# A change to a kernel

A Trainium2 kernel in raw Bass. Each change is traced through the code before it is run; then its result is given, and at the end why.

## The kernel

This version passes the check below. Parts that the changes do not touch are left out, as marked.

~~~python
from contextlib import ExitStack
import concourse.bass as bass
from concourse import mybir
P = 128
F32, F16 = mybir.dt.float32, mybir.dt.float16
I32, U32 = mybir.dt.int32, mybir.dt.uint32
ALU = mybir.AluOpType
ACT = mybir.ActivationFunctionType
AX = mybir.AxisListType
ENG = mybir.EngineType
ds = bass.ds
W_SCALE = 64.0
Y_SCALE = 16.0
INV_SCALE = 16384.0
EPS = 1e-5
FAR = 1.0e6
def ceil_div(a, b):
    return -(-a // b)
def wait_from_first(eng, sem, value):
    if not (isinstance(value, int) and value <= 0):
        eng.wait_ge(sem, value)
def build(nc, a, out):
    N, D = a["x"].shape
    E = a["src"].shape[0]
    R = a["L0_gnn_W"].shape[0]
    NX = a["L0_ffn_Wr"].shape[1]
    H = a["L0_ffn_W1"].shape[2]
    NT = ceil_div(N, P)
    LAST = N - (NT - 1) * P
    ET = ceil_div(E, P)
    EC = ceil_div(ET, P)
    KC = D // P
    HC = H // P
    UNROLL = 8
    COUNT_STEPS = ceil_div(ET + NT - 1, NT)
    GROUPS = ceil_div(ET + NT - 1, UNROLL)
    PAIRS = GROUPS * UNROLL
    PW = max(COUNT_STEPS * NT, PAIRS + UNROLL)
    PW = ceil_div(PW, UNROLL) * UNROLL
    DUMMY = NT
    ST = (2 * N) // P + NX
    assert PW <= 512 and ST % 2 == 0 and KC == 2 and NT % 2 == 1 and D == 256
    x, src, dst, typ = a["x"], a["src"], a["dst"], a["edge_type_8"]
    y_table = nc.dram_tensor("y_table", (NT * P * R, 2 * D), F16).ap()
    xn_table = nc.dram_tensor("xn_table", (NT * P, D), F32).ap()
    with ExitStack() as whole:
        def sem(name):
            return whole.enter_context(nc.semaphore(name))
        def sb(name, shape, dt, ctx=whole):
            return ctx.enter_context(nc.sbuf_tensor(name, shape, dt))
        def ps(name, ctx, shape=(P, 512), dt=F32):
            return ctx.enter_context(nc.psum_tensor(name, list(shape), dt))
# ... lines 53 to 65 left out
        def link(dve, ins):
            done_steps[0] += 1
            ins.then_inc(steps, 1)
            dve.wait_ge(steps, done_steps[0])
# ... lines 70 to 82 left out
        with ExitStack() as to2:
# ... lines 84 to 89 left out
            with ExitStack() as s1:
# ... lines 91 to 138 left out
                FULL_C = E // (P * P)
                FULL_T = E // P - FULL_C * P
                TAIL = E - (E // P) * P
                with nc.Block() as block:
                    @block.sync
                    def _(sp):
                        sp.wait_ge(pads_set, 4)
                        for t, i in ((dst_i, dst), (src_i, src), (typ_i, typ)):
                            sp.dma_start(t[:, 0:FULL_C, :], i[0:FULL_C * P * P].rearrange(
                                "(c p e) -> p c e", c=FULL_C, p=P)).then_inc(edges_loaded, 16)
                            sp.dma_start(t[0:FULL_T, FULL_C, :], i[FULL_C * P * P:(E // P) * P].rearrange(
                                "(p e) -> p e", e=P)).then_inc(edges_loaded, 16)
                            sp.dma_start(t[FULL_T:FULL_T + 1, FULL_C, 0:TAIL], i[(E // P) * P:E].rearrange(
                                "(p e) -> p e", p=1)).then_inc(edges_loaded, 16)
                        sp.dma_start(xs[:, 0:NT - 1, :], x[0:(NT - 1) * P, :].rearrange(
                            "(t p) d -> p t d", p=P)).then_inc(x_loaded, 16)
                        sp.dma_start(xs[0:LAST, NT - 1, :], x[(NT - 1) * P:N, :]).then_inc(x_loaded, 16)
                        for c in range(KC):
                            sp.dma_start(wg32[:, c, 0:R, :], a["L0_gnn_W"][:, c * P:(c + 1) * P, :].rearrange(
                                "r k o -> k r o")).then_inc(wg_loaded, 16)
                            sp.dma_start(wg32[:, c, R, :], a["L0_gnn_W_root"][c * P:(c + 1) * P, :]
                                         ).then_inc(wg_loaded, 16)
                    @block.scalar
                    def _(act):
                        GB = KC * NX
                        act.dma_start(raw[0:GB, :], a["L0_ffn_ln_g"].rearrange("e (c k) -> (e c) k", k=P)
                                      ).then_inc(params_loaded, 16)
                        act.dma_start(raw[GB:2 * GB, :], a["L0_ffn_ln_b"].rearrange("e (c k) -> (e c) k", k=P)
                                      ).then_inc(params_loaded, 16)
                        act.dma_start(raw[2 * GB:, :], a["L0_ffn_b1"].rearrange("e (c k) -> (e c) k", k=P)
                                      ).then_inc(params_loaded, 16)
                        act.dma_start(bias_row[:], a["L0_gnn_bias"].partition_broadcast(P)).then_inc(rows_loaded, 16)
                        act.dma_start(br_row[:], a["L0_ffn_br"].partition_broadcast(P)).then_inc(rows_loaded, 16)
                        act.dma_start(wr[:], a["L0_ffn_Wr"].rearrange("(c k) e -> k c e", k=P)
                                      ).then_inc(rows_loaded, 16)
                        act.wait_ge(wg_loaded, 16 * 2 * KC)
                        for c in range(KC):
                            nc.scalar.activation(wgh[:, c, :], wg32[:, c, :, :].rearrange("p r o -> p (r o)"),
                                                 ACT.Copy, scale=W_SCALE).then_inc(wgh_ready, 1)
                        act.wait_ge(var_ready, 1)
                        nc.scalar.activation(std[:], var_eps[:], ACT.Sqrt).then_inc(root_ready, 1)
                        act.wait_ge(shift_ready, 1)
                        for t in range(NT):
                            nc.scalar.activation(xs[:, t, :], xs[:, t, :], ACT.Identity, bias=shift[:, t:t + 1],
                                                 scale=rstd[:, t:t + 1])
                    @block.gpsimd
                    def _(pool):
                        pool.memset(dst_i[:, EC - 1, :], -1).then_inc(pads_set, 1)
                        pool.memset(src_i[:, EC - 1, :], 0).then_inc(pads_set, 1)
                        pool.memset(typ_i[:, EC - 1, :], 0).then_inc(pads_set, 1)
                        pool.memset(xs[:, NT - 1, :], 0.0).then_inc(pads_set, 1)
                        pool.memset(zeros_h[:], 0.0)
                        pool.memset(ones[:], 1.0).then_inc(ident_base, 1)
                        imp = dict(allow_small_or_imprecise_dtypes=True)
                        pool.iota(iota_row[:], [[1, P]], base=0, channel_multiplier=0, **imp).then_inc(consts_ready, 1)
                        pool.iota(iota_h[:], [[1, P]], base=0, channel_multiplier=0, **imp).then_inc(consts_ready, 1)
                        pool.iota(iota_col[:], [[P, NT]], base=0, channel_multiplier=1, **imp).then_inc(consts_ready, 1)
                        pool.iota(iota_pair[:], [[1, PW]], base=0, channel_multiplier=0, **imp).then_inc(consts_ready, 1)
                        pool.iota(iota_rel[:], [[1, R]], base=0, channel_multiplier=0, **imp).then_inc(consts_ready, 1)
                        pool.iota(tile_no[:], [[P, EC]], base=0, channel_multiplier=1, **imp).then_inc(consts_ready, 1)
                        pool.wait_ge(ident_base, 1)
                        pool.affine_select(out=ident[:], in_=ones[:], compare_op=ALU.is_equal, fill=0.0,
                                           base=0, pattern=[[-1, P]], channel_multiplier=1).then_inc(consts_ready, 1)
                        pool.affine_select(out=ident_h[:], in_=ones[:], compare_op=ALU.is_equal, fill=0.0,
                                           base=0, pattern=[[-1, P]], channel_multiplier=1).then_inc(consts_ready, 1)
                        pool.affine_select(out=lower[:], in_=ones[:], compare_op=ALU.is_gt, fill=0.0,
                                           base=0, pattern=[[1, P]], channel_multiplier=-1).then_inc(consts_ready, 1)
                    @block.vector
                    def _(dve):
                        V = nc.vector
# ... lines 209 to 267 left out
                    def _(pe):
                        pe.wait_ge(consts_ready, 9)
                        pe.wait_ge(params_loaded, 48)
                        nr = raw.shape[0]
                        pe.transpose(p_par[:, 0:nr], raw[:], ident[0:nr, 0:nr]).then_inc(par_turned, 1)
                        pe.wait_ge(spans_ready, 1)
                        pe.matmul(p_prefix[:, 0:EC], lower[:], span[:], start=True, stop=True)
                        pe.matmul(p_total[:, 0:EC], ones[:], span[:], start=True, stop=True).then_inc(prefix_ready, 1)
                        pe.wait_ge(hot_ready, EC)
                        for t, p in ((off_f, p_off), (dst_f, p_dst), (seg_f, p_seg), (typ_f, p_typ)):
                            for c in range(EC):
                                mm = pe.matmul(p[:, 0:PW], t[:, c, :], pair_hot[:, c, :],
                                               start=(c == 0), stop=(c == EC - 1))
                            mm.then_inc(pair_cols_ready, 1)
            with ExitStack() as s2:
                CS, NY = COUNT_STEPS, R * D // 512
# ... lines 284 to 313 left out
                with nc.Block() as block:
# ... lines 315 to 354 left out
                    def _(act):
                        def split_hi(t, par):
                            wait_from_first(act, turned, t - 1)
                            nc.scalar.activation(parts[:, par, 0, :], tile_of(xs, t), ACT.Copy).then_inc(hi_split, 1)
                        def keep_turned(t, par):
                            act.wait_ge(turned, t + 1)
                            wait_from_first(act, root_made, t - 1)
                            nc.scalar.activation(xt[:, par, :], p_turn[:, 0:2 * KC * P], ACT.Copy).then_inc(xt_ready, 1)
                        def tick(t, half, par):
                            if is_tile(t + 2):
                                split_hi(t + 2, par)
                            if is_tile(t + 1):
                                keep_turned(t + 1, 1 - par)
                            wait_from_first(act, counts_made, t - 1)
                            nc.scalar.activation(rel_now[:, par, :, :], rel_hot[:, ds(t * CS, CS), :], ACT.Copy
                                                 ).then_inc(rels_set, 1)
                            wait_from_first(act, y_stored[par], 16 * half)
                            for q in range(NY):
                                act.wait_ge(y_made, NY * t + (q + 1))
                                nc.scalar.activation(ystage[:, par, 2 * q:2 * q + 2, 0, :],
                                                     p_y[q][:, :].rearrange("p (r d) -> p r d", d=D),
                                                     ACT.Copy, scale=Y_SCALE / W_SCALE).then_inc(y_hi, 1)
                        split_hi(0, 0)
                        split_hi(1, 1)
                        keep_turned(0, 0)
                        over_tiles(act, tick)
                    @block.sync
                    def _(sp):
                        def tick(t, half, par):
                            sp.wait_ge(y_lo, NY * t + NY)
                            row = y_rows[t, :, :] if isinstance(t, int) else \
                                y_rows[ds(t, 1), :, :].rearrange("a p d -> (a p) d")
                            sp.dma_start(row, ystage[:, par, :, :, :].rearrange("p r i d -> p (r i d)")
                                         ).then_inc(y_stored[par], 16)
                        over_tiles(sp, tick)
                        sp.wait_ge(y_stored[0], 16 * ((NT + 1) // 2))
                        sp.wait_ge(y_stored[1], 16 * (NT // 2))
                    @block.vector
                    def _(dve):
                        V = nc.vector
# ... lines 395 to 428 left out
        with ExitStack() as s3:
            U = UNROLL
            PIECE = H // 2
# ... lines 432 to 452 left out
            UNITS = KC * NX
# ... lines 454 to 478 left out
            with nc.Block() as block:
                @block.sync
                def _(sp):
                    def unit(kind, i):
                        for piece in range(2):
                            wait_from_first(sp, w_lo, 2 * (i + kind * UNITS) + (piece - 1))
                            if kind == 0:
                                source = w1_src[ds(i, 1), :, piece * PIECE:(piece + 1) * PIECE].rearrange("a k h -> (a k) h")
                            else:
                                q = HC // 4
                                source = w2_src[ds(i, 1), :, piece * q:(piece + 1) * q, :].rearrange("a k q d -> (a k) q d")
                            sp.dma_start(staged(kind, piece), source).then_inc(w_loaded[piece], 16)
                    unit(0, 0)
                    with sp.Fori(1, UNITS) as i:
                        unit(0, i)
                    with sp.Fori(0, UNITS) as i:
                        unit(1, i)
                @block.gpsimd
                def _(pool):
                    def tick(g, half, par, kind, i):
                        if is_group(g):
                            pool.wait_ge(idx_set, g + 1)
                            for j in range(U):
                                if j % 2 == 0:
                                    wait_from_first(pool, summed, g * U + (j + 2 - 2 * U))
                                    pool.sem_inc(gather_clear)
                                pool.indirect_dma_start(
                                    out=gathered[:, par, j, :, :].rearrange("p i d -> p (i d)"), out_offset=None,
                                    in_=y_table[:, :], in_offset=bass.IndirectOffsetOnAxis(ap=idx_now[:, par, j:j + 1], axis=0),
                                ).then_inc(rows_in[par], 16)
                    over_groups(pool, tick)
                @block.scalar
                def _(act):
                    def set_idx(g, half, par):
                        if is_group(g):
                            wait_from_first(act, rows_in[par], 16 * U * half)
                            nc.scalar.activation(idx_now[:, par, :], row_idx[:, ds(g * U, U)], ACT.Copy).then_inc(idx_set, 1)
                    def keep_turned(g, par):
                        if is_group(g):
                            act.wait_ge(hots_turned, g + 1)
                            wait_from_first(act, inv_found, g - 1)
                            nc.scalar.activation(hot_t[:, par, :], p_hot[par][:, :], ACT.Copy).then_inc(hots_kept, 1)
                    def hot_hi(g, par):
                        if is_group(g):
                            act.wait_ge(weighed, g + 1)
                            wait_from_first(act, summed, g * U - U)
                            for j in range(U):
                                ins = nc.scalar.activation(hot_w[:, par, 0, j, :], hot[:, par, j, :], ACT.Copy,
                                                           scale=weight[:, par, j, 0:1])
                            ins.then_inc(hots_hi, 1)
                    def w_hi_part(kind, i, piece):
                        if kind is not None:
                            act.wait_ge(w_loaded[piece], 16 * (i + kind * UNITS) + 16)
                            nc.scalar.activation(w_part(kind, i, piece, 0), staged(kind, piece),
                                                 ACT.Copy, scale=W_SCALE).then_inc(w_hi, 1)
                    def tick(g, half, par, kind, i):
                        if not isinstance(g, int) or g >= 2:
                            set_idx(g, half, par)
                        w_hi_part(kind, i, 0)
                        hot_hi(g - 1, 1 - par)
                        keep_turned(g, par)
                        w_hi_part(kind, i, 1)
                    set_idx(0, 0, 0)
                    set_idx(1, 0, 1)
                    over_groups(act, tick)
# ... lines 544 to 549 left out
                            for j in range(U):
                                mm = pe.transpose(p_hot[par][:, j * P:(j + 1) * P], hot[:, par, j, :], ident_h[:])
                            mm.then_inc(hots_turned, 1)
                    def lookup(g, par):
                        if is_group(g):
                            nos = blocks(g, ENG.PE)
                            pe.wait_ge(hots_kept, g + 1)
                            wait_from_first(pe, picks_made, g - 1)
                            for j in range(U):
                                mm = pe.matmul(p_inv[par][:, j * 2 * R:(j + 1) * 2 * R], hot_t[:, par, j * P:(j + 1) * P],
                                               inv_parts[:, ds(nos[j], 1), :, :].rearrange("p a i r -> p (a i r)"),
                                               start=True, stop=True)
                            mm.then_inc(inv_found, 1)
                    def sum_pairs(g, half, par, js):
                        if is_group(g):
                            if js[0] == 0:
                                pe.wait_ge(hots_hi, g + 1)
                                pe.wait_ge(hots_lo, 4 * g + 4)
                                pe.wait_ge(rows_in[par], 16 * U * half + 16 * U)
                            for j in js:
                                wait_from_first(pe, added, g * U + (j - 3))
                                for n, (hp, yp) in enumerate(((0, 0), (0, 1), (1, 0))):
                                    mm = pe.matmul(p_sum[j % 4][:, 0:D], hot_w[:, par, hp, j, :], gathered[:, par, j, yp, :],
                                                   start=(n == 0), stop=(n == 2))
                                mm.then_inc(summed, 1)
                    def tick(g, half, par, kind, i):
                        sum_pairs(g - 2, half - 1, par, range(0, U // 2))
                        turn(g, par)
                        sum_pairs(g - 2, half - 1, par, range(U // 2, U))
                        lookup(g, par)
                    over_groups(pe, tick)
                @block.vector
                def _(dve):
                    V = nc.vector
                    def add(g, j, nos):
                        if is_group(g):
                            dve.wait_ge(summed, g * U + (j + 1))
                            wait_from_first(dve, added, g * U + j)
                            here = acc[:, ds(nos[j], 1), :].rearrange("p a d -> p (a d)")
                            V.scalar_tensor_tensor(here, p_sum[j % 4][:, 0:D], 1.0 / (Y_SCALE * INV_SCALE), here,
                                                   ALU.mult, ALU.add).then_inc(added, 1)
                    QUARTER = U // 4
                    def one_hots(g, par, quarter):
                        if is_group(g):
                            if quarter == 0:
                                wait_from_first(dve, hots_hi, g - 1)
                                wait_from_first(dve, hots_lo, 4 * g - 4)
                            at = slice(quarter * QUARTER, (quarter + 1) * QUARTER)
                            V.tensor_tensor(hot[:, par, at, :], iota_h[:].unsqueeze(1).to_broadcast([P, QUARTER, P]),
                                            dst_rel[:, ds(g * U + at.start, QUARTER)].unsqueeze(2).to_broadcast([P, QUARTER, P]),
                                            ALU.is_equal).then_inc(hots3, 1)
                    def pick(g, par):
                        if is_group(g):
                            dve.wait_ge(inv_found, g + 1)
                            wait_from_first(dve, weighed, g)
                            V.tensor_tensor(picked[:], p_inv[par][:, 0:U * 2 * R].rearrange("p (u i r) -> p u i r", u=U, r=R),
                                            rel_hot[:, ds(g * U, U), :].unsqueeze(2).to_broadcast([P, U, 2, R]),
                                            ALU.mult).then_inc(picks_made, 1)
                    def weigh(g, par):
                        if is_group(g):
                            dve.wait_ge(picks_made, g + 1)
                            V.tensor_reduce(weight[:, par, :, :], picked[:], AX.X, ALU.add).then_inc(weighed, 1)
                    def hot_lo(g, par, quarter):
                        if is_group(g):
                            if quarter == 0:
                                dve.wait_ge(weighed, g + 1)
                                wait_from_first(dve, summed, g * U - U)
                            at = slice(quarter * QUARTER, (quarter + 1) * QUARTER)
                            V.tensor_tensor(hot_w[:, par, 1, at, :], hot[:, par, at, :],
                                            weight[:, par, at, 1].unsqueeze(2).to_broadcast([P, QUARTER, P]),
                                            ALU.mult).then_inc(hots_lo, 1)
                    def w_lo_part(kind, i, piece):
                        if kind is not None:
                            dve.wait_ge(w_hi, 2 * (i + kind * UNITS) + (piece + 1))
                            V.scalar_tensor_tensor(w_part(kind, i, piece, 1), staged(kind, piece), W_SCALE,
                                                   w_part(kind, i, piece, 0), ALU.mult, ALU.subtract).then_inc(w_lo, 1)
                    def tick(g, half, par, kind, i):
                        nos = blocks(g - 2, ENG.DVE) if is_group(g - 2) else None
                        one_hots(g, par, 0)
                        add(g - 2, 0, nos)
                        pick(g - 1, 1 - par)
                        one_hots(g, par, 1)
                        add(g - 2, 1, nos)
                        weigh(g - 1, 1 - par)
                        one_hots(g, par, 2)
                        add(g - 2, 2, nos)
                        one_hots(g, par, 3)
                        for j in range(3, 7):
                            add(g - 2, j, nos)
                            hot_lo(g - 1, 1 - par, j - 3)
                            if j == 4:
                                w_lo_part(kind, i, 0)
                        add(g - 2, 7, nos)
                        w_lo_part(kind, i, 1)
                    over_groups(dve, tick)
        logits = sb("logits", [P, NT, NX], F32)
        slot_read = sb("slot_read", [P, ST], F32)
        slot_add = sb("slot_add", [P, ST], F32)
        slot_w = sb("slot_w", [P, ST], F32)
        tile_expert = sb("tile_expert", [P, ST], I32)
        b2_rows = sb("b2_rows", [P, NX, D], F32)
        b2_loaded = sem("b2_loaded")
        TG = 5
        NG = NT // TG
        assert NT == TG * NG and NG % 2 == 1 and NG >= 3
        def row_group(t, n, ap):
            return ap[ds(t * P, n * P), :].rearrange("(t p) d -> p t d", p=P)
        with ExitStack() as s4:
            x_in = sb("x_in", [P, 2, TG, D], F32, s4)
            xr = sb("xr", [P, 2, TG, D], F32, s4)
            xn = sb("xn", [P, TG, D], F32, s4)
            xr_t = sb("xr_t", [P, 2, D], F32, s4)
            stats = sb("stats4", [P, TG, 6], F32, s4)
            mv = sb("mv4", [P, TG, 2], F32, s4)
            var_eps, std, rstd = (sb(n, [P, 2, TG], F32, s4) for n in ("var_eps4", "std4", "rstd4"))
            shift = sb("shift", [P, TG], F32, s4)
            total, squares = sb("total", [P, TG], F32, s4), sb("squares", [P, TG], F32, s4)
            mean2, mean2_sq, var2 = (sb(n, [P, TG], F32, s4) for n in ("mean2", "mean2_sq", "var2"))
            squared = dst_rel[:, 0:D]
            p_turn = [ps(f"p_turn4{k}", s4) for k in range(2)]
            p_logit = [ps(f"p_logit{k}", s4) for k in range(2)]
            x_in_loaded = [sem("x_in_loaded0"), sem("x_in_loaded1")]
            x1_ready, x1_stored, xn_ready, xn_stored = sem("x1_ready"), sem("x1_stored"), sem("xn_ready"), sem("xn_stored")
            var_ready, root_ready, shift_ready = sem("var_ready4"), sem("root_ready4"), sem("shift_ready")
            xr_ready, squared_steps = sem("xr_ready"), sem("squared_steps")
            turned, kept, tile_logit, logit_kept = sem("turned4"), sem("kept4"), sem("tile_logit"), sem("logit_kept")
            with nc.Block() as block:
                @block.sync
                def _(sp):
                    def load(g):
                        par = g % 2
                        if g == NG - 1:
                            sp.dma_start(x_in[:, par, 0:TG - 1, :], row_group(g * TG, TG - 1, x)).then_inc(x_in_loaded[par], 16)
                            sp.dma_start(x_in[0:LAST, par, TG - 1, :], x[(NT - 1) * P:N, :]).then_inc(x_in_loaded[par], 16)
                        else:
                            sp.dma_start(x_in[:, par, :, :], row_group(g * TG, TG, x)).then_inc(x_in_loaded[par], 16)
                    load(0)
                    load(1)
                    sp.dma_start(b2_rows[:], a["L0_ffn_b2"].partition_broadcast(P)).then_inc(b2_loaded, 16)
                    for g in range(NG + 1):
                        if g < NG:
                            sp.wait_ge(x1_ready, g + 1)
                            if g + 2 < NG:
                                load(g + 2)
                            sp.dma_start(row_group(g * TG, TG, out), acc[:, g * TG:(g + 1) * TG, :]).then_inc(x1_stored, 16)
                        if g > 0:
                            sp.wait_ge(xn_ready, g)
                            sp.dma_start(row_group((g - 1) * TG, TG, xn_table), xn[:]).then_inc(xn_stored, 16)
                    sp.dma_start(out[NT * P:N + P, :], acc[0:N + P - NT * P, NT, :]).then_inc(x1_stored, 16)
                    sp.wait_ge(x1_stored, 16 * (NG + 1))
                    sp.wait_ge(xn_stored, 16 * NG)
                @block.vector
                def _(dve):
                    V = nc.vector
                    link(dve, V.memset(var_eps[:, 1, :], 1.0))
                    for g in range(NG + 1):
                        if g < NG:
                            nodes = acc[:, g * TG:(g + 1) * TG, :]
                            dve.wait_ge(x_in_loaded[g % 2], 16 * (g // 2) + (32 if g == NG - 1 else 16))
                            V.scalar_tensor_tensor(nodes, nodes, 0.0, x_in[:, g % 2, :, :], ALU.max, ALU.add).then_inc(x1_ready, 1)
                            dve.wait_ge(x1_ready, g + 1)
                            for t in range(TG):
                                ins = V.bn_stats(stats[:, t, :], nodes[:, t, :])
                            link(dve, ins)
                            for t in range(TG):
                                ins = V.bn_aggr(mv[:, t, :], stats[:, t, :])
                            link(dve, ins)
                            last = V.tensor_scalar(var_eps[:, 0, :], mv[:, :, 1], EPS, None, ALU.add)
                        if g > 0:
                            dve.wait_ge(squared_steps, TG * g)
                            wait_from_first(dve, xn_ready, g - 1)
                            link(dve, V.tensor_scalar(mean2[:], total[:], 1.0 / D, None, ALU.mult))
                            link(dve, V.tensor_tensor(mean2_sq[:], mean2[:], mean2[:], ALU.mult))
                            link(dve, V.scalar_tensor_tensor(var2[:], squares[:], 1.0 / D, mean2_sq[:], ALU.mult, ALU.subtract))
                            last = V.tensor_scalar(var_eps[:, 1, :], var2[:], EPS, None, ALU.add)
                        last.then_inc(var_ready, 1)
                        dve.wait_ge(root_ready, g + 1)
                        inverse_of_root(dve, rstd, std, var_eps)
                        if g < NG:
                            V.scalar_tensor_tensor(shift[:], mv[:, :, 0], -1.0, rstd[:, 0, :], ALU.mult, ALU.mult).then_inc(shift_ready, 1)
                        if g > 0:
                            wait_from_first(dve, xn_stored, 16 * (g - 1))
                            for t in range(TG):
                                ins = V.tensor_scalar(xn[:, t, :], xr[:, (g - 1) % 2, t, :], mean2[:, t:t + 1],
                                                      rstd[:, 1, t:t + 1], ALU.subtract, ALU.mult)
                            ins.then_inc(xn_ready, 1)
                            dve.wait_ge(tile_logit, TG * g)
                            V.tensor_tensor(logits[:, (g - 1) * TG:g * TG, :],
                                            p_logit[(g - 1) % 2][:, 0:TG * NX].rearrange("p (t e) -> p t e", e=NX),
                                            br_row[:].unsqueeze(1).to_broadcast([P, TG, NX]), ALU.add).then_inc(logit_kept, 1)
                @block.scalar
                def _(act):
                    EARLY = 2
                    def keep(g, t):
                        act.wait_ge(turned, TG * g + (t + 1))
                        if t < 2:
                            wait_from_first(act, tile_logit, TG * g)
                        else:
                            act.wait_ge(tile_logit, TG * g + (t - 1))
                        nc.scalar.activation(xr_t[:, t % 2, :], p_turn[t % 2][:, 0:D], ACT.Copy).then_inc(kept, 1)
                    for g in range(NG + 1):
                        act.wait_ge(var_ready, g + 1)
                        nc.scalar.activation(std[:], var_eps[:], ACT.Sqrt).then_inc(root_ready, 1)
                        if g > 0:
                            for t in range(EARLY, TG):
                                keep(g - 1, t)
                        if g == NG:
                            break
                        act.wait_ge(shift_ready, g + 1)
                        for t in range(TG):
                            nc.scalar.activation(xr[:, g % 2, t, :], acc[:, g * TG + t, :], ACT.Identity, bias=shift[:, t:t + 1],
                                                 scale=rstd[:, 0, t:t + 1], accum_out=total[:, t:t + 1]).then_inc(xr_ready, 1)
                        for t in range(TG):
                            act.wait_ge(xr_ready, TG * g + (t + 1))
                            wait_from_first(act, squared_steps, TG * g + t)
                            nc.scalar.activation(squared, xr[:, g % 2, t, :], ACT.Square,
                                                 accum_out=squares[:, t:t + 1]).then_inc(squared_steps, 1)
                            if t < EARLY:
                                keep(g, t)
                @block.tensor
                def _(pe):
                    pe.wait_ge(rows_loaded, 48)
                    for g in range(NG):
                        def turn(t):
                            pe.wait_ge(xr_ready, TG * g + (t + 1))
                            if t < 2:
                                wait_from_first(pe, kept, TG * g)
                            else:
                                pe.wait_ge(kept, TG * g + (t - 1))
                            for c in range(KC):
                                mm = pe.transpose(p_turn[t % 2][:, c * P:(c + 1) * P], xr[:, g % 2, t, c * P:(c + 1) * P], ident[:])
                            mm.then_inc(turned, 1)
                        wait_from_first(pe, logit_kept, g - 1)
                        turn(0)
                        for t in range(TG):
                            if t + 1 < TG:
                                turn(t + 1)
                            pe.wait_ge(kept, TG * g + (t + 1))
                            for c in range(KC):
                                mm = pe.matmul(p_logit[g % 2][:, t * NX:(t + 1) * NX], xr_t[:, t % 2, c * P:(c + 1) * P],
                                               wr[:, c, :], start=(c == 0), stop=(c == KC - 1))
                            mm.then_inc(tile_logit, 1)
        with ExitStack() as s4b:
            def arr(name, shape, dt=F32):
                return sb(name, [P] + list(shape), dt, s4b)
            iota_e, iota_slot = arr("iota_e", [NX]), arr("iota_slot", [ST])
            hot_k = arr("hot_k", [2, NT, NX])
            top = [arr(f"top{k}", [NT]) for k in range(2)]
            lower_than, cand, rest = (arr(n, [NT, NX]) for n in ("lower_than", "cand", "rest"))
            which, gap, ratio, one_more = (arr(n, [NT]) for n in ("which", "gap", "ratio", "one_more"))
            wk = arr("wk", [2, NT])
            valid, far, tok1 = (arr(n, [NT]) for n in ("valid", "far", "tok1"))
            chosen, both, scan0, scan1, place = (arr(n, [NT, NX]) for n in ("chosen", "both", "scan0", "scan1", "place"))
            fill, tiles_f, begin_e, end_e, base_e = (arr(n, [NX]) for n in ("fill", "tiles_f", "begin_e", "end_e", "base_e"))
            fill_i, tiles_i = arr("fill_i", [NX], I32), arr("tiles_i", [NX], I32)
            where, place_k = arr("where", [2, NT]), arr("place_k", [2, NT, NX])
            where_i, tile_i = arr("where_i", [2, NT], I32), arr("tile_i", [2, NT], I32)
            slot_tile, slot_row = arr("slot_tile", [2, NT]), arr("slot_row", [2, NT])
            ended, expert_f = arr("ended", [ST, NX]), arr("expert_f", [ST])
            row_hot, tile_hot = arr("row_hot", [2, TG, P]), arr("tile_hot", [2, TG, ST])
            tile_vals = arr("tile_vals", [2, TG, 2, ST])
            trash, unused = arr("trash", [1]), arr("unused", [ST])
            p_rank, p_tot, p_slot = ps("p_rank", s4b), ps("p_tot", s4b), ps("p_slot", s4b)
            iotas_ready, gap_ready, ratio_ready = sem("iotas_ready"), sem("gap_ready"), sem("ratio_ready")
            chosen_ready, ranks_ready = sem("chosen_ready"), sem("ranks_ready")
            tile_hots, token_vals, weight_vals, vals_used = (
                sem(n) for n in ("tile_hots", "token_vals", "weight_vals", "vals_used"))
            with nc.Block() as block:
                @block.gpsimd
                def _(pool):
                    imp = dict(allow_small_or_imprecise_dtypes=True)
                    pool.iota(iota_e[:], [[1, NX]], base=0, channel_multiplier=0, **imp).then_inc(iotas_ready, 1)
                    pool.iota(iota_slot[:], [[1, ST]], base=0, channel_multiplier=0, **imp).then_inc(iotas_ready, 1)
                    pool.iota(trash[:], [[0, 1]], base=N + 1, channel_multiplier=1, **imp).then_inc(iotas_ready, 1)
                    for u in range(2 * NG):
                        k, tiles = u % 2, slice(u // 2 * TG, (u // 2 + 1) * TG)
                        pool.wait_ge(tile_hots, u + 1)
                        pool.tensor_tensor(tile_vals[:, k, :, 0, :], tile_hot[:, k, :, :],
                                           tok1[:, tiles].unsqueeze(2).to_broadcast([P, TG, ST]),
                                           ALU.mult).then_inc(token_vals, 1)
                @block.scalar
                def _(act):
                    act.wait_ge(gap_ready, 1)
                    nc.scalar.activation(ratio[:], gap[:], ACT.Exp).then_inc(ratio_ready, 1)
                @block.tensor
                def _(pe):
                    pe.wait_ge(chosen_ready, 1)
                    flat = chosen[:].rearrange("p t e -> p (t e)")
                    pe.matmul(p_rank[:, 0:NT * NX], lower[:], flat, start=True, stop=True)
                    pe.matmul(p_tot[:, 0:NT * NX], ones[:], flat, start=True, stop=True).then_inc(ranks_ready, 1)
                    for u in range(2 * NG):
                        pe.wait_ge(token_vals, u + 1)
                        pe.wait_ge(weight_vals, u + 1)
                        for t in range(TG):
                            mm = pe.matmul(p_slot[:, 0:2 * ST], row_hot[:, u % 2, t, :],
                                           tile_vals[:, u % 2, t, :, :].rearrange("p a s -> p (a s)"),
                                           start=(u + t == 0), stop=(u == 2 * NG - 1 and t == TG - 1))
                        mm.then_inc(vals_used, 1)
                @block.vector
                def _(dve):
                    V = nc.vector
                    grid = [P, NT, NX]
                    def per_tile(ap):
                        return ap.unsqueeze(2).to_broadcast(grid)
                    def per_expert(ap):
                        return ap.unsqueeze(1).to_broadcast(grid)
                    dve.wait_ge(iotas_ready, 3)
                    for k, source in enumerate((logits, rest)):
                        link(dve, V.tensor_reduce(top[k][:], source[:], AX.X, ALU.max))
                        link(dve, V.tensor_tensor(lower_than[:], source[:], per_tile(top[k][:]), ALU.is_lt))
                        link(dve, V.scalar_tensor_tensor(cand[:], lower_than[:], 99.0, per_expert(iota_e[:]), ALU.mult, ALU.add))
                        link(dve, V.tensor_reduce(which[:], cand[:], AX.X, ALU.min))
                        link(dve, V.tensor_tensor(hot_k[:, k, :, :], per_expert(iota_e[:]), per_tile(which[:]), ALU.is_equal))
                        if k == 0:
                            link(dve, V.scalar_tensor_tensor(rest[:], hot_k[:, 0, :, :], -1.0e30, logits[:], ALU.mult, ALU.add))
                    V.tensor_tensor(gap[:], top[1][:], top[0][:], ALU.subtract).then_inc(gap_ready, 1)
                    V.tensor_scalar(valid[:], iota_col[:], float(N), None, ALU.is_lt)
                    V.tensor_scalar(far[:], iota_col[:], float(N), FAR, ALU.is_ge, ALU.mult)
                    V.tensor_scalar(tok1[:], iota_col[:], 1.0, None, ALU.add)
                    link(dve, V.tensor_tensor(both[:], hot_k[:, 0, :, :], hot_k[:, 1, :, :], ALU.add))
                    V.tensor_tensor(chosen[:], both[:], per_tile(valid[:]), ALU.mult).then_inc(chosen_ready, 1)
                    dve.wait_ge(ratio_ready, 1)
                    link(dve, V.tensor_scalar(one_more[:], ratio[:], 1.0, None, ALU.add))
                    link(dve, V.reciprocal(wk[:, 0, :], one_more[:]))
                    link(dve, V.tensor_tensor(wk[:, 1, :], wk[:, 0, :], ratio[:], ALU.mult))
                    dve.wait_ge(ranks_ready, 1)
                    link(dve, V.tensor_copy(scan0[:], p_tot[:, 0:NT * NX].rearrange("p (t e) -> p t e", e=NX)))
                    old, new, shift = scan0, scan1, 1
                    while shift < NT:
                        V.tensor_copy(new[:, 0:shift, :], old[:, 0:shift, :])
                        link(dve, V.tensor_tensor(new[:, shift:, :], old[:, shift:, :], old[:, 0:NT - shift, :], ALU.add))
                        old, new, shift = new, old, 2 * shift
                    link(dve, V.tensor_scalar(fill[:], old[:, NT - 1, :], float(P - 1), None, ALU.add))
                    link(dve, V.tensor_copy(fill_i[:], fill[:]))
                    link(dve, V.tensor_scalar(tiles_i[:], fill_i[:], 7, None, ALU.arith_shift_right))
                    link(dve, V.tensor_copy(tiles_f[:], tiles_i[:]))
                    link(dve, V.memset(begin_e[:, 0:1], 0.0))
                    for e in range(1, NX):
                        link(dve, V.tensor_tensor(begin_e[:, e:e + 1], begin_e[:, e - 1:e], tiles_f[:, e - 1:e], ALU.add))
                    V.tensor_scalar(base_e[:], begin_e[:], float(P), None, ALU.mult)
                    link(dve, V.tensor_tensor(end_e[:], begin_e[:], tiles_f[:], ALU.add))
                    link(dve, V.tensor_tensor(ended[:], end_e[:].unsqueeze(1).to_broadcast([P, ST, NX]),
                                              iota_slot[:].unsqueeze(2).to_broadcast([P, ST, NX]), ALU.is_le))
                    link(dve, V.tensor_reduce(expert_f[:], ended[:], AX.X, ALU.add))
                    link(dve, V.tensor_scalar(expert_f[:], expert_f[:], float(NX - 1), None, ALU.min))
                    V.tensor_copy(tile_expert[:], expert_f[:])
                    link(dve, V.tensor_tensor(new[:], old[:], p_tot[:, 0:NT * NX].rearrange("p (t e) -> p t e", e=NX), ALU.subtract))
                    link(dve, V.tensor_tensor(place[:], new[:], p_rank[:, 0:NT * NX].rearrange("p (t e) -> p t e", e=NX), ALU.add))
                    link(dve, V.tensor_tensor(place[:], place[:], per_expert(base_e[:]), ALU.add))
                    link(dve, V.tensor_tensor(place_k[:], place[:].unsqueeze(1).to_broadcast([P, 2, NT, NX]), hot_k[:], ALU.mult))
                    link(dve, V.tensor_reduce(where[:], place_k[:], AX.X, ALU.add))
                    link(dve, V.tensor_copy(where_i[:], where[:]))
                    link(dve, V.tensor_scalar(tile_i[:], where_i[:], 7, None, ALU.arith_shift_right))
                    link(dve, V.tensor_copy(slot_tile[:], tile_i[:]))
                    link(dve, V.scalar_tensor_tensor(slot_row[:], slot_tile[:], -float(P), where[:], ALU.mult, ALU.add))
                    link(dve, V.tensor_tensor(slot_tile[:], slot_tile[:], far[:].unsqueeze(1).to_broadcast([P, 2, NT]), ALU.add))
                    for u in range(2 * NG):
                        k, tiles = u % 2, slice(u // 2 * TG, (u // 2 + 1) * TG)
                        wait_from_first(dve, vals_used, u - 1)
                        V.tensor_tensor(tile_hot[:, k, :, :], iota_slot[:].unsqueeze(1).to_broadcast([P, TG, ST]),
                                        slot_tile[:, k, tiles].unsqueeze(2).to_broadcast([P, TG, ST]),
                                        ALU.is_equal).then_inc(tile_hots, 1)
                        V.tensor_tensor(row_hot[:, k, :, :], iota_row[:].unsqueeze(1).to_broadcast([P, TG, P]),
                                        slot_row[:, k, tiles].unsqueeze(2).to_broadcast([P, TG, P]), ALU.is_equal)
                        dve.wait_ge(tile_hots, u + 1)
                        V.tensor_tensor(tile_vals[:, k, :, 1, :], tile_hot[:, k, :, :],
                                        wk[:, k, tiles].unsqueeze(2).to_broadcast([P, TG, ST]), ALU.mult).then_inc(weight_vals, 1)
                    dve.wait_ge(vals_used, 2 * NG)
                    V.tensor_scalar(slot_read[:], p_slot[:, 0:ST], -1.0, 0.0, ALU.add, ALU.max)
                    link(dve, V.tensor_scalar(unused[:], p_slot[:, 0:ST], 0.0, trash[:, 0:1], ALU.is_equal, ALU.mult))
                    V.scalar_tensor_tensor(slot_add[:], p_slot[:, 0:ST], -1.0, unused[:], ALU.add, ALU.add)
                    V.tensor_copy(slot_w[:], p_slot[:, ST:2 * ST])
        with ExitStack() as s5:
            HALF = HC // 2
            SU = 4
            assert (ST - 4) % SU == 0
            rows = sb("rows", [P, 2, D], F32, s5)
            xe = sb("xe", [P, KC, P], F32, s5)
            xe_h = sb("xe_h", [P, 2, KC, P], F16, s5)
            xe_l = sb("xe_l", [P, 2, KC, P], F16, s5)
            h32 = sb("h32", [P, 2, HALF * P], F32, s5)
            h_h = sb("h_h", [P, 2, H], F16, s5)
            h_l = sb("h_l", [P, 2, H], F16, s5)
            y_lo = sb("y_lo", [P, D], F32, s5)
            y0 = sb("y0", [P, D], F32, s5)
            y = sb("y", [P, 2, D], F32, s5)
            read_now = sb("read_now", [P, 2], U32, s5)
            add_now = sb("add_now", [P, 2], U32, s5)
            p_x = ps("p_x", s5)
            p_h = [ps(f"p_h{k}", s5) for k in range(2)]
            p_y = [ps(f"p_y5{k}", s5) for k in range(2)]
            read_set, add_set, issue_clear = sem("read_set"), sem("add_set"), sem("issue_clear")
            rows_in = [sem("slot_rows_in0"), sem("slot_rows_in1")]
            y_added = [sem("y_added0"), sem("y_added1")]
            turned, xe_made, xe_hi, xe_ready = sem("turned5"), sem("xe_made"), sem("xe_hi"), sem("xe_ready")
            hidden_made, gelu_done, h_hi, h_ready = sem("hidden_made"), sem("gelu_done"), sem("h_hi"), sem("h_ready")
            y_lo_made = sem("y_lo_made")
            y_made, y_part, y_ready = sem("y_made5"), sem("y_part"), sem("y_ready")
            w1h_f, w1l_f = (w[:].rearrange("p a h -> p (a h)") for w in (w1h, w1l))
            w2_f = w2[:].rearrange("p a q i d -> p (a q i d)")
            def experts_of(engine, lo, n):
                return nc.values_load_multi_w_load_instructions(
                    tile_expert[0:1, ds(lo, n)], engines=(engine,), min_val=0, max_val=NX - 1,
                    skip_runtime_bounds_check_because="clamped on chip")[1]
            def exists(s):
                return not isinstance(s, int) or 0 <= s < ST
            def over_slots(eng, tick):
                def unit(s, half, n):
                    for u in range(n):
                        tick(s + u, half + u // 2, u % 2, n, u)
                unit(0, 0, 2)
                with eng.Fori(0, (ST - 4) // SU) as i:
                    unit(SU * i + 2, (SU // 2) * i + 1, SU)
                unit(ST - 2, ST // 2 - 1, 2)
            def over_tiles5(eng, engine, tick, lo, n):
                def with_experts(s, half, par, size, u):
                    if u == 0:
                        first, end = s + lo, s + lo + size + n - 1
                        if isinstance(s, int):
                            held[0] = [None] * max(0, -first) + list(experts_of(
                                engine, max(0, first), min(end, ST) - max(0, first))) + [None] * max(0, end - ST)
                        else:
                            held[0] = experts_of(engine, first, size + n - 1)
                    tick(s, half, par, *held[0][u:u + n])
                held = [None]
                over_slots(eng, with_experts)
            with nc.Block() as block:
                @block.gpsimd
                def _(pool):
                    def gather(s, half, par):
                        if exists(s):
                            pool.wait_ge(read_set, s + 1)
                            wait_from_first(pool, turned, s - 1)
                            pool.sem_inc(issue_clear)
                            pool.indirect_dma_start(
                                out=rows[:, par, :], out_offset=None, in_=xn_table[:, :],
                                in_offset=bass.IndirectOffsetOnAxis(ap=read_now[:, par:par + 1], axis=0),
                            ).then_inc(rows_in[par], 16)
                    def add_out(s, half, par):
                        if exists(s):
                            pool.wait_ge(add_set, s + 1)
                            pool.wait_ge(y_ready, s + 1)
                            if not (isinstance(s, int) and s == 0):
                                pool.wait_ge(y_added[1 - par], 16 * (half + par))
                            pool.sem_inc(issue_clear)
                            pool.indirect_dma_start(
                                out=out[:, :], out_offset=bass.IndirectOffsetOnAxis(ap=add_now[:, par:par + 1], axis=0),
                                in_=y[:, par, :], in_offset=None, compute_op=ALU.add,
                            ).then_inc(y_added[par], 16)
                    def tick(s, half, par, size, u):
                        gather(s + 2, half + 1, par)
                        add_out(s - 2, half - 1, par)
                    gather(0, 0, 0)
                    gather(1, 0, 1)
                    over_slots(pool, tick)
                    add_out(ST - 2, (ST - 2) // 2, (ST - 2) % 2)
                    add_out(ST - 1, (ST - 1) // 2, (ST - 1) % 2)
                    pool.wait_ge(y_added[0], 16 * (ST // 2))
                    pool.wait_ge(y_added[1], 16 * (ST // 2))
                @block.scalar
                def _(act):
                    def set_read(s, half, par):
                        if exists(s):
                            wait_from_first(act, rows_in[par], 16 * half)
                            nc.scalar.activation(read_now[:, par:par + 1], slot_read[:, ds(s, 1)], ACT.Copy).then_inc(read_set, 1)
                    def set_add(s, half, par):
                        if exists(s):
                            wait_from_first(act, y_added[par], 16 * half)
                            nc.scalar.activation(add_now[:, par:par + 1], slot_add[:, ds(s, 1)], ACT.Copy).then_inc(add_set, 1)
                    def x_hi(s, par):
                        if exists(s):
                            act.wait_ge(xe_made, KC * s + KC)
                            nc.scalar.activation(xe_h[:, par, :, :], xe[:], ACT.Copy).then_inc(xe_hi, 1)
                    def tick(s, half, par, expert):
                        set_read(s + 2, half + 1, par)
                        set_add(s - 2, half - 1, par)
                        for k in range(2):
                            act.wait_ge(hidden_made, 2 * s + (k + 1))
                            wait_from_first(act, h_ready, 2 * s - (1 - k))
                            for q in range(HALF):
                                ins = nc.scalar.activation(
                                    h32[:, k, q * P:(q + 1) * P], p_h[k][:, q * P:(q + 1) * P], ACT.Gelu,
                                    bias=params[:, ds(expert * HC + (B10 + k * HALF + q), 1)], scale=1.0 / W_SCALE)
                            ins.then_inc(gelu_done, 1)
                            if k == 0:
                                x_hi(s + 1, 1 - par)
                            act.wait_ge(gelu_done, 2 * s + (k + 1))
                            wait_from_first(act, y_made, s - 1)
                            nc.scalar.activation(h_h[:, par, k * HALF * P:(k + 1) * HALF * P], h32[:, k, :], ACT.Copy).then_inc(h_hi, 1)
                    set_read(0, 0, 0)
                    set_read(1, 0, 1)
                    x_hi(0, 0)
                    over_tiles5(act, ENG.Activation, tick, 0, 1)
                    set_add(ST - 2, (ST - 2) // 2, (ST - 2) % 2)
                    set_add(ST - 1, (ST - 1) // 2, (ST - 1) % 2)
                @block.tensor
                def _(pe):
                    def turn(s, half, par):
                        if exists(s):
                            pe.wait_ge(rows_in[par], 16 * half + 16)
                            for c in range(KC):
                                mm = pe.transpose(p_x[:, c * P:(c + 1) * P], rows[:, par, c * P:(c + 1) * P], ident[:])
                            mm.then_inc(turned, 1)
                    def up(s, par, expert, hc):
                        k, q = divmod(hc, HALF)
                        if hc == 0:
# ... lines 1056 to 1091 left out
                def _(dve):
                    V = nc.vector
# ... lines 1094 to 1134 left out
def kernel(**inputs):
# ... lines 1136 to 1140 left out
    for name, value in inputs.items():
        value = np.ascontiguousarray(value)
        arrays[f"in_{name}"] = value
        aps[name] = nc.dram_tensor(f"in_{name}", value.shape, mybir.dt.from_np(value.dtype), kind="ExternalInput").ap()
    n, d = inputs["x"].shape
    out = nc.dram_tensor("out_0", (n + P, d), F32, kind="ExternalOutput").ap()
# ... lines 1147 to 1150 left out
~~~

## The check

Each version is built for the chip and then run in the instruction-level simulator with its race detector on. The run must end, and the outputs must be finite and agree with the reference within bounds. A version can fail by a data race, a semaphore race, a deadlock, NaN or inf, wrong values, a read of memory that it has not written, or a refusal by the build. The simulator fills memory that was never written with NaN and refuses most reads of bytes that still belong to an earlier tile.

## Change 1, to the kernel above

~~~diff
--- before.py
+++ after.py
@@ -696,8 +696,6 @@
                             sp.wait_ge(xn_ready, g)
                             sp.dma_start(row_group((g - 1) * TG, TG, xn_table), xn[:]).then_inc(xn_stored, 16)
                     sp.dma_start(out[NT * P:N + P, :], acc[0:N + P - NT * P, NT, :]).then_inc(x1_stored, 16)
-                    sp.wait_ge(x1_stored, 16 * (NG + 1))
-                    sp.wait_ge(xn_stored, 16 * NG)
                 @block.vector
                 def _(dve):
                     V = nc.vector
@@ -815,6 +813,10 @@
             tile_hots, token_vals, weight_vals, vals_used = (
                 sem(n) for n in ("tile_hots", "token_vals", "weight_vals", "vals_used"))
             with nc.Block() as block:
+                @block.sync
+                def _(sp):
+                    sp.wait_ge(x1_stored, 16 * (NG + 1))
+                    sp.wait_ge(xn_stored, 16 * NG)
                 @block.gpsimd
                 def _(pool):
                     imp = dict(allow_small_or_imprecise_dtypes=True)
~~~

### Trace

1. Hunk 1 deletes two SP waits at the end of the s4 block: `x1_stored >= 16 * (NG + 1)` and `xn_stored >= 16 * NG`. Hunk 2 adds an SP body to the s4b block with the same two waits. No DMA, increment, shape or operand changes.

2. Counts. `x1_stored` gets one increment of 16 per group plus one for the tail row block, so 16 * (NG + 1). `xn_stored` gets 16 for each g = 1..NG, so 16 * NG. With NG = 5 these are 96 and 80. Both semaphores come from `whole`, so both names and values survive s4. The moved waits are reachable and cannot hang.

3. Does s5 still see finished DRAM? `gather` reads `xn_table` and `add_out` accumulates into `out`. Both are in the block after s4b, and SP cannot leave s4b before the two full counts. The Trainium skill's DMA page states that only the full increment means the data has landed, and that is what SP waits for. The block boundary then orders the other engines after SP, as it did before. The DRAM side closes.

4. Which SBUF bytes do the in-flight stores read? The `out` stores read `acc`, including `acc[..., NT, :]`. `acc` is not allocated in s4, and no printed s4b line writes it. `p_rank`, `p_tot` and `p_slot` are PSUM, which DMA cannot reach. The `out` stores therefore do no harm during s4b.

5. The `xn_table` stores read `xn[:]`, declared `sb("xn", [P, TG, D], F32, s4)`. Trips: at g = 1 DVE writes xn with no prior store. At g = 2 it first waits for 16, so store 0 is finished. At g = NG it waits for 16 * (NG - 1), so all but the last store are finished. SP then issues the last store after `xn_ready >= NG`. In s4 the deleted SP wait was the only wait for that store's completion; its issue on the queue says nothing about its read being finished.

6. After SP issues it and the tail store, s4 closes and xn's space is returned. Does s4b take that space? The persistent tensors (`logits`, `b2_rows` and so on) are declared before s4, so both stacks begin at the same level if allocation is stacked. In s4, `x_in` is 2*5*256*4 = 10240 B and `xr` is another 10240 B. `xn` then lies at offsets 20480 to 25600.

7. The s4b sizes depend on NT, NX and ST, whose input values are not printed. The assertions permit NT = 25. Taking NX = 8 and ST = 58: the arrays before `row_hot` add up to about 14276 B; `row_hot` adds 2*5*128*4 = 5120 B, to 19396; `tile_hot` adds 2320 B, to 21716; `tile_vals` adds 4640 B, to 26356. `tile_hot` and `tile_vals` then cover xn's bytes. With NT = 15 and ST near 38 the total is near 18.6 KB and ends below xn. With more tiles the overlap moves to `row_hot` and earlier arrays. The overlap is thus likely but depends on size.

8. Does a line order those writes after the store? DVE in s4b waits on `iotas_ready`, `ratio_ready`, `ranks_ready`, `vals_used`, `tile_hots` and `steps`. Pool waits on `tile_hots`; PE waits on `chosen_ready`, `token_vals` and `weight_vals`; ACT waits on `gap_ready`. None waits on `xn_stored`, and the new SP body increments nothing that they wait on. SP waits in parallel with `V.tensor_tensor(tile_hot[:, k, :, :], ...)` and Pool's write to `tile_vals`.

9. Could the boundary between the two blocks order it? It can join the engines' instruction streams. The DMA is executed by separate engines, and its completion is reported by its semaphore, which nobody has waited for at that point. The SBUF page also gives DMA its own ports, so no port contention would hold DVE back. In time, the first possible overlapping write comes after dozens of linked DVE steps, and the store may well be over by then. That would keep values right, but it is timing and not an order.

10. Other places: semaphore increments are unchanged and the moved waits still ask for the full counts of all the stores, so no new semaphore race appears. The added waits are ordinary SP operations and the build has no reason to refuse them. `inverse_of_root` is left out, but it handles rstd, std and var_eps and does not bear on the store.

11. Forecast: the first fault is the last `xn_table` store still reading the released xn bytes while DVE or Pool writes s4b arrays placed there, with no wait between them. The race detector should report this even if values survive. The doubt rests on the unseen sizes that fix the overlap, since at the smallest permitted NT the arrays would stop short of xn.

Verdict before the run: it fails with a data race (chance of passing: 27 in 100).

### Result

The version failed with a data race.

~~~text
RaceCondition: Single-core race (core 0)
WRITE(tile_hot) without proper synchronization with prior op READ(xn) that updates xn_stored to 80, but this WRITE only waited on xn_stored >= 64. The prior op is SDMA packets on HWDGE queue of SP (qSPDynamicHW) engines 0,1,2,3,4,5,6,7,8,9,10,11,12,13,14,15 (#120 on engine 0).
Prior Instruction I-6057 :  SP DMACopy wait:S[xn_ready]>=5 out=[dt.float32@xn_table_set+655360:[[256, 128], [32768, 5], [1, 256]]] in=[dt.float32@xn_set:[[1280, 128], [256, 5], [1, 256]]] queue=qSPDynamicHW mode=Copy oob_is_err=True cce_op=AluOpType.bypass single_packet=False ant_dge_precooked=True  update:S[xn_stored]+=16
Current Instruction I-6902 : DVE TensorTensor wait:S[dve_steps]>=129 out=[dt.float32@tile_hot_set:[[560, 128], [1, 280]]] in=[dt.float32@iota_slot_set:[[56, 128], [0, 5], [1, 56]], dt.float32@slot_tile_set:[[50, 128], [1, 5], [0, 56]]] op=AluOpType.is_equal  update:S[tile_hots]++1
~~~

## Trying a fix

Step 8 found this fault: the `xn_table` store I-6057 that brings `xn_stored` to 80 still reads `xn` while DVE's I-6902 writes `tile_hot`, covered only to 64. DVE must wait for 80 before the `u` loop; Pool's `tile_vals` then follows through `tile_hots`.

~~~diff
--- before.py
+++ after.py
@@ -906,4 +906,5 @@
                     link(dve, V.scalar_tensor_tensor(slot_row[:], slot_tile[:], -float(P), where[:], ALU.mult, ALU.add))
                     link(dve, V.tensor_tensor(slot_tile[:], slot_tile[:], far[:].unsqueeze(1).to_broadcast([P, 2, NT]), ALU.add))
+                    dve.wait_ge(xn_stored, 16 * NG)
                     for u in range(2 * NG):
                         k, tiles = u % 2, slice(u // 2 * TG, (u // 2 + 1) * TG)
~~~

The wait for 80 precedes every write of `tile_hot`, `row_hot` and `tile_vals`, and all NG increments are already issued, so it cannot hang. With NT = 25, ST = 56 and likely NX = 8, `tile_hot` ends near 21556 and `tile_vals` near 26036, so only these two cover xn. `trash`, which Pool writes early, lies beyond 25600. The risk is other padding or an unseen tensor that shifts the layout. Chance of passing: 88 in 100.

The patched version passed the check.

The run confirms that the wait for 80 ahead of the loop clears the reported race and uncovers no second one; it was not run on a chip. It cures the fault and keeps both moved waits. The store no longer overlaps the DVE steps from the loop on. The place fits these sizes: with more tiles, arrays written before the loop could reach xn's bytes, and the wait would have to move up.

## Why change 1 failed

The Trainium skill's DMA page decides the case: only the full semaphore increment shows that a DMA is done. Before the change SP's two waits stood inside the s4 block, so that block could not end, nor xn's bytes be reused, until the last store had finished.

A chip is exposed too: a late read would put wrong rows into `xn_table`. Many linked DVE steps come first, so actual damage is a matter of timing; not run.

The trace in hindsight. The forecast was right, by the real cause. Steps 5 and 8 decided it, and both hold.

Step 7 worked from guessed sizes, "Taking NX = 8 and ST = 58". The message's rows give NT = 25 and ST = 56, which with NX = 8 moves `tile_hot` from 19396–21716 to 19316–21556, still across xn's start at 20480. The sum leaves out any padding. Without padding the k = 0 half would end at 20436, 44 B short of xn, yet the reported write is that half: its output `tile_hot_set:[[560, 128], [1, 280]]` carries no offset. The real offsets then lie somewhat higher, which no line shows.

Step 6 rested on stacked allocation, which the reported pair bears out. The result settles the doubt about overlap in step 11. Step 10 set `inverse_of_root` aside unseen, without consequence: the patched version passes with it untouched.

To carry over. When a DMA completion wait moves out of the block whose scope frees the DMA's SBUF source, find every engine that writes the arrays placed there afterwards, and check that each of them, itself or through a chain it waits on, comes after the full count of the last store that reads those bytes.
